# A change to a kernel

A Trainium2 kernel in raw Bass. Each change is traced through the code before it is run; then its result is given, and at the end why.

## The inputs

From the reference program:

~~~python
kernel_name = 'mk_vit_tower_cls_d2_tok_img1024_r4_97586e'
~~~

The reference program's inputs, by name, type and shape:

~~~text
x: float32 [8, 256, 256, 1]
cls_tok: float32 [1, 1, 256]
L0_tok_Wa: float32 [1024, 1]
L0_tok_ba: float32 [1]
L0_tok_Wd1: float32 [3072, 3]
L0_tok_bd1: float32 [3]
L0_tok_Wd2: float32 [12288, 3]
L0_tok_bd2: float32 [3]
L0_tok_Wd3: float32 [49152, 3]
L0_tok_bd3: float32 [3]
L0_attn_Wq: float32 [256, 256]
L0_attn_bq: float32 [256]
L0_attn_Wk: float32 [256, 256]
L0_attn_bk: float32 [256]
L0_attn_Wv: float32 [256, 256]
L0_attn_bv: float32 [256]
L0_attn_Wo: float32 [256, 256]
L0_attn_bo: float32 [256]
L0_ffn_wg: float32 [256, 8]
L0_ffn_W1: float32 [8, 256, 1024]
L0_ffn_b1: float32 [8, 1024]
L0_ffn_W2: float32 [8, 1024, 256]
L0_ffn_b2: float32 [8, 256]
L1_attn_Wq: float32 [256, 512]
L1_attn_Wkv: float32 [256, 1024]
L1_attn_Wo: float32 [512, 256]
L1_attn_bo: float32 [256]
L1_attn_rel_emb: float32 [32, 8]
L1_ffn_w1: float32 [256, 1024]
L1_ffn_b1: float32 [1024]
L1_ffn_w2: float32 [1024, 256]
L1_ffn_b2: float32 [256]
~~~

## The kernel

This version passes the check below. Parts that the changes do not touch are left out, as marked.

~~~python
from contextlib import ExitStack
import numpy as np
import concourse.bass as bass
from concourse import mybir
ALU = mybir.AluOpType
ACT = mybir.ActivationFunctionType
AX = mybir.AxisListType
F32 = mybir.dt.float32
F32R = mybir.dt.float32r
I32 = mybir.dt.int32
U32 = mybir.dt.uint32
P = 128
B = 8
ROWS = 256
D = 256
# ... lines 16 to 18 left out
TPB = ROWS // P
NT = B * TPB
# ... lines 21 to 29 left out
MR = -(-CAP // MT)
SLOTS = E * CAP
FAR = 1 << 20
H1 = 8
HD1 = 64
INNER = H1 * HD1
KI = INNER // P
# ... lines 37 to 40 left out
MATS = {}
def _columns(spec):
    at = 0
# ... lines 44 to 50 left out
def _shape_constants():
    f = np.float32
    m = np.zeros((P, N_MATS), f)
    def put(name, a):
        at, n = MATS[name]
# ... lines 56 to 74 left out
    after = np.zeros((P, B, B))
# ... lines 76 to 81 left out
    before = np.zeros((B, NT, E))
# ... lines 83 to 112 left out
def vit_tower_kernel(nc, dram, out):
    ctx = ExitStack()
    with ctx:
        def sem(name):
            return ctx.enter_context(nc.semaphore(name))
        def sb(name, shape, dt=F32, scope=ctx):
            return scope.enter_context(nc.sbuf_tensor(name, shape, dt))
# ... lines 120 to 123 left out
        bank = [ctx.enter_context(nc.psum_tensor(f"bank{i}", [P, 512], F32)) for i in range(3)]
        kvbank = ctx.enter_context(nc.psum_tensor("kvbank", [P, 2, 512], F32))
        bank += [ctx.enter_context(nc.psum_tensor(f"bank{i}", [P, 512], F32)) for i in range(3, 6)]
        mats = sb("mats", [P, N_MATS])
        def mat(name, parts=P):
            at, n = MATS[name]
            return mats[0:parts, at:at + n]
        ident, ones = mat("ident"), mat("ones")
        hrow = sb("hrow", [P, NT, D])
        hcls = sb("hcls", [B, D])
# ... lines 134 to 149 left out
        bias_rev = nc.dram_tensor("bias_rev", [H1, 2 * ROWS], F32, kind="Internal").ap()
# ... lines 151 to 166 left out
        def high(engine, x, to):
            return (engine.copy if engine is nc.scalar else engine.tensor_copy)(to, x)
        def low_part(engine, x, of, to):
            return engine.tensor_tensor(to, x, of.bitcast(F32), ALU.subtract)
# ... lines 171 to 414 left out
                    ins = nc.tensor.transpose(bank[3][:, B * k:B * k + B], xc0[:, P * k:P * k + P], mat("ident", B)[:, 0:B])
# ... lines 416 to 448 left out
        scope = ExitStack()
# ... lines 450 to 486 left out
        with nc.Block() as block:
            @block.sync
            def _(sp):
# ... lines 490 to 497 left out
                for t in range(TPB):
                    n, at = 1 + P * (t + 1), (1 + P) * t
                    rows = bass.AP(tensor=bias_rev.tensor, offset=ROWS - P * t - P, ap=[[1, P], [2 * ROWS, H1], [1, n]])
# ... lines 501 to 555 left out
            def _(dve):
# ... lines 557 to 567 left out
                def norm0(b, slot):
                    for t in range(TPB):
                        at = bass.ds(b * TPB + t, 1)
# ... lines 571 to 577 left out
                def rotate(b, slot, first):
# ... lines 579 to 581 left out
                    for m in range(KD):
                        cols = slice(ROWS * m, ROWS * m + ROWS)
# ... lines 584 to 594 left out
                def residual(b, slot):
# ... lines 596 to 610 left out
                    for t in range(TPB):
                        at = bass.ds(b * TPB + t, 1)
# ... lines 613 to 619 left out
                def image(b, slot, first, last):
# ... lines 621 to 627 left out
                    nc.vector.tensor_tensor(vtkm[:, :, :], bank[3][:, 0:D].rearrange("p (g n) -> p g n", g=KD),
                                            mat("blocks").rearrange("p (g n) -> p g n", g=KD), ALU.mult).then_inc(s["vtk_ready"], 1)
# ... lines 630 to 636 left out
            def _(act):
                def evac_xt(b, slot, early):
# ... lines 639 to 641 left out
                    nc.scalar.copy(xt0[slot][:, :, :], bank[0][:, :].rearrange("p (k n) -> p k n", k=KD)).then_inc(s["xt_ready"], 1)
                def evac_expert_rows(b):
                    act.wait_ge(s["x1t_ps"], b + 2)
                    nc.scalar.copy(x1t[:, :, :], bank[0][:, :].rearrange("p (k n) -> p k n", k=KD)).then_inc(s["x1t_ready"], 1)
                    act.wait_ge(s["lg_ps"], b + 1)
                    nc.scalar.copy(logits[:, tiles(b), :], bank[0][:, 0:TPB * E].rearrange("p (t e) -> p t e", t=TPB)).then_inc(s["lg_done"], 1)
                evac_xt(0, 0, True)
                act.wait_ge(s["nh"], 2)
                def image(b, slot, first, last):
# ... lines 651 to 655 left out
                    nc.scalar.copy(gs[:, :, :], bank[4][:, :].rearrange("p (g n) -> p g n", g=KD)).then_inc(s["g_ready"], 1)
# ... lines 657 to 659 left out
                    nc.scalar.copy(clsrow[0:1, bass.ds(b, 1), :].rearrange("p o d -> p (o d)"), bank[3][0:1, D:2 * D]).then_inc(s["cls_copied"], 1)
# ... lines 661 to 663 left out
            def _(pe):
# ... lines 665 to 671 left out
                nc.tensor.matmul(bank[1][0:H1, :], emb[:, :], hot[:, :], start=True, stop=True).then_inc(bias["brev_ps"], 1)
# ... lines 673 to 767 left out
        with nc.Block() as block:
# ... lines 769 to 788 left out
            def _(dve):
                dve.wait_ge(s["cls_in"], 16 * B)
                dve.wait_ge(s["hcb"], 1)
                nc.vector.tensor_tensor(hcls[:, :], clsatt[:, :], hcb[:, :], ALU.add).then_inc(s["hcls"], 1)
                dve.wait_ge(s["hcls"], 1)
                nc.vector.bn_stats(statc[:, :], hcls[:, :]).then_inc(s["stat"], 1)
# ... lines 795 to 799 left out
                nc.vector.tensor_scalar(xcls[:, :], hcls[:, :], mvc[:, 0:1], rstdc[:, 0:1], ALU.subtract, ALU.mult).then_inc(s["xcls"], 1)
# ... lines 801 to 808 left out
                nc.vector.tensor_tensor(wt2[:, :, :], oh[:, :, :], mat("order").rearrange("p (t e) -> p t e", e=E), ALU.mult).then_inc(s["oh_w"], 1)
# ... lines 810 to 814 left out
                nc.vector.tensor_tensor(ohcm[:, :, :], rep(oh[0:B, NT, :], 1, NT), mat("before", B).rearrange("p (t e) -> p t e", e=E), ALU.mult).then_inc(s["cls_m"], 1)
# ... lines 816 to 824 left out
                nc.vector.tensor_tensor(wt2[:, :, :], rk[:, :, :], oh[:, :, :], ALU.mult).then_inc(s["step"], 1)
# ... lines 826 to 828 left out
                nc.vector.tensor_tensor(rk[:, :, :], rk[:, :, :], oh[:, :, :], ALU.mult).then_inc(s["step"], 1)
# ... lines 830 to 833 left out
                nc.vector.tensor_scalar(mx, valid, -float(FAR), float(FAR), ALU.mult, ALU.add).then_inc(s["step"], 1)
# ... lines 835 to 840 left out
                nc.vector.tensor_tensor(back_pairs[:, :, 1, :], by_tile(prob), by_tile(valid), ALU.mult).then_inc(s["idx"], 1)
                nc.vector.tensor_scalar(back_cls[:, 0:1].bitcast(U32), slot[0:B, NT:NTC], float(SLOTS - 1), 0.0, ALU.min, ALU.max).then_inc(s["idx"], 1)
                nc.vector.tensor_tensor(back_cls[:, 1:2], prob[0:B, NT:NTC], valid[0:B, NT:NTC], ALU.mult).then_inc(s["idx"], 1)
                dve.wait_ge(w1_high, 1)
                low_part(nc.vector, w1[:, :, :], w1h[0][:, :, :], w1l[0][:, :, :]).then_inc(w1_low, 1)
                dve.wait_ge(w2_high, 1)
                low_part(nc.vector, w2[:, :, :], w2h[0][:, :, :], w2l[0][:, :, :]).then_inc(w2_low, 1)
            @block.scalar
            def _(act):
                for h in range(H1):
                    act.wait_ge(bias["flip_ps"], h + 1)
                    nc.scalar.copy(toeplitz[:, h, :], bank[4 + h % 2][:, 0:SCOLS]).then_inc(bias["flip_out"], 1)
                act.wait_ge(s["xct_ps"], 1)
                nc.scalar.copy(x1ct[:, :, :], bank[0][:, 0:KD * B].rearrange("p (k b) -> p k b", k=KD)).then_inc(s["xct"], 1)
                act.wait_ge(s["lg_ps"], 1)
                nc.scalar.copy(logits[0:B, NT, :], bank[1][0:B, 0:E]).then_inc(s["lg"], 1)
# ... lines 857 to 859 left out
                high(nc.scalar, w1[:, :, :], w1h[0][:, :, :]).then_inc(w1_high, 1)
                act.wait_ge(w2_in, 16)
                high(nc.scalar, w2[:, :, :], w2h[0][:, :, :]).then_inc(w2_high, 1)
# ... lines 863 to 871 left out
                    ins = nc.tensor.transpose(bank[0][:, B * k:B * k + B], xcls[:, P * k:P * k + P], mat("ident", B)[:, 0:B])
# ... lines 873 to 896 left out
        hpairs, hrow = hrow, xrow
        yrow = hpairs
        in_order = sem("in_order")
        scope = ExitStack()
# ... lines 901 to 932 left out
        with nc.Block() as block:
            @block.sync
            def _(sp):
# ... lines 936 to 940 left out
                def rows_in_order():
                    with nc.allow_non_contiguous_dma(reason="a row is a kilobyte"):
                        for t in range(TPB):
                            for r in range(2):
                                some = slice(P // 2 * t, P // 2 * t + P // 2)
                                sp.dma_start(hrow[r:P:2, t:NT:TPB, :], hpairs[some, r:NT:TPB, :]).then_inc(in_order, 16)
# ... lines 947 to 972 left out
            def _(pool):
                def expert(e, slot, use, first, last):
                    if not last:
                        for w, wh, wl, w_high, w_low in ((w1, w1h, w1l, w1_high, w1_low), (w2, w2h, w2l, w2_high, w2_low)):
                            pool.wait_ge(w_high, e + 2)
                            low_part(nc.gpsimd, w[:, :, :], wh[1 - slot][:, :, :], wl[1 - slot][:, :, :]).then_inc(w_low, 1)
                    else:
                        w, parts = attn1_weights[0]
                        pool.wait_ge(l1_high, 1)
                        low_part(nc.gpsimd, w, parts[0], parts[1]).then_inc(l1_low, 1)
                per_expert(pool, expert)
            @block.vector
            def _(dve):
# ... lines 986 to 996 left out
                def expert(e, slot, use, first, last):
                    for m in range(KF + 1):
                        if m < KF:
                            dve.wait_ge(s["gelu"], e * KF + m + 1)
                            high(nc.vector, hraw[:, m % RING, :], hth[:, m, :]).then_inc(s["hth"], 1)
                        if m:
                            dve.wait_ge(s["hth"], e * KF + m)
                            low_part(nc.vector, hraw[:, (m - 1) % RING, :], hth[:, m - 1, :], htl[:, m - 1, :]).then_inc(s["htl"], 1)
                    if not last:
                        rows_low(e + 1)
                    else:
                        for i in (1, 2):
                            w, parts = attn1_weights[i]
                            dve.wait_ge(l1_high, i + 1)
                            low_part(nc.vector, w, parts[0], parts[1]).then_inc(l1_low, 1)
# ... lines 1012 to 1019 left out
            def _(act):
# ... lines 1021 to 1027 left out
                def expert(e, slot, use, first, last):
                    for m in range(KF):
# ... lines 1030 to 1032 left out
                        nc.scalar.activation(hraw[:, m % RING, :], kvbank[:, m % 2, 0:MT * MR], ACT.Gelu, bias=b1t[:, bass.ds(e * KF + m, 1)]).then_inc(s["gelu"], 1)
                    if not last:
                        rows_high(e + 1)
                        for w, wh, w_in, w_high in ((w1, w1h, w1_in, w1_high), (w2, w2h, w2_in, w2_high)):
                            act.wait_ge(w_in, 16 * e + 32)
                            high(nc.scalar, w[:, :, :], wh[1 - slot][:, :, :]).then_inc(w_high, 1)
                    else:
                        act.wait_ge(l1_in, 16 * 4)
                        act.wait_ge(s["y_ps"], E - 1)
                        for w, parts in attn1_weights:
                            high(nc.scalar, w, parts[0]).then_inc(l1_high, 1)
                per_expert(act, expert)
            @block.tensor
            def _(pe):
# ... lines 1047 to 1050 left out
                            ins = nc.tensor.transpose(bank[k][:, MR * t:MR * t + MR], xe[slot][:, t, P * k:P * k + P], mat("ident", MR)[:, 0:MR])
                    ins.then_inc(s["xet_ps"], 1)
                pe.wait_ge(s["b_in"], 32)
                nc.tensor.transpose(bank[5][:, 0:E * KF], b1rows[:, :], mat("ident", E * KF)[:, 0:E * KF]).then_inc(s["b1_ps"], 1)
                turn_rows(0, 0, 1)
                def expert(e, slot, use, first, last):
                    pe.wait_ge(w1_low, e + 1)
                    pe.wait_ge(s["xel"], e + 1)
                    for m in range(KF):
                        if not (first and m < 2):
                            pe.wait_ge(s["gelu"], e * KF + m - 1)
                        for k in range(KD):
                            cols = slice(P * m, P * m + P)
# ... lines 1064 to 1071 left out
                    for t in range(MT):
                        o = bank[3][0:MR, D * t:D * t + D] if t < 2 else bank[4][0:MR, 0:D]
                        rows = slice(MR * t, MR * t + MR)
# ... lines 1075 to 1105 left out
        def statistics3(dve, p):
            for t in range(TP):
                nc.vector.bn_stats(stat3[:, t, :], hrow[:, TP * p + t, :]).then_inc(f["stat"], 1)
# ... lines 1109 to 1134 left out
        def rows_high3(act, p):
            act.wait_ge(f["x_ps"], p + 1)
            for k in range(KD):
                ins = high(nc.scalar, turned3(p, k), x3h[p % 2][:, k, :])
            ins.then_inc(f["xh"], 1)
        def rows_low3(dve, p):
            dve.wait_ge(f["xh"], p + 1)
            for k in range(KD):
                ins = low_part(nc.vector, turned3(p, k), x3h[p % 2][:, k, :], x3l[p % 2][:, k, :])
            ins.then_inc(f["xl"], 1)
        gath = [sem(f"gathered{t}") for t in range(NTC)]
        scope = ExitStack()
# ... lines 1147 to 1152 left out
        varc2 = sb("varc2", [B, 1], scope=scope)
        rstdc2 = sb("rstdc2", [B, 1], scope=scope)
        xc2 = sb("xc2", [B, D], scope=scope)
# ... lines 1156 to 1168 stand in the diff
        vrow = [sb(f"vrow_{i}", [P, TPB, INNER], scope=scope) for i in range(2)]
        sx = [sb(f"sx_{i}", [P, SCOLS], scope=scope) for i in range(2)]
        low = sb("low", [P, 2, TPB], scope=scope)
# ... lines 1172 to 1178 stand in the diff
        names = ("xn2 x2t_ps x2h x2l x2c pick qk_ps even_out odd_out s_ps smax p_done inv norm pt_ps pt_even pt_odd pv "
                 "oth ot wo_ps hb h_done").split()
        s = {n: sem("b_" + n) for n in names}
# ... lines 1182 to 1188 left out
        BIAS_ROWS = (0, 32)
        turned_at = (1, 2 + P, 2 + 2 * P)
        def both(parts, *at):
            return [p[at] for p in parts]
        def unit_out(slot, u):
            kind, m = UNIT[u]
            if kind == "v":
                return vrow[slot][:, m, :], kvbank[:, u % 2, :]
            return qk[slot][:, m if kind == "q" else KI + m, :], kvbank[:, u % 2, 0:POS]
        def attended(c):
            return bank[5][:, ROWS * (c % 2):ROWS * (c % 2) + ROWS]
        with nc.Block() as block:
# ... lines 1201 to 1207 left out
            def _(pool):
                def fetch(t):
                    b, half = divmod(t, TPB)
                    at = back[:, half, 0, b:b + 1].bitcast(U32)
                    nc.gpsimd.indirect_dma_start(yrow[:, t, :], None, ybuf[:, :], bass.IndirectOffsetOnAxis(at, 0)).then_inc(gath[t], 16)
                def picked(slot, column):
                    nc.gpsimd.tensor_copy(pick[slot][:, :], column.broadcast_to([P, P])).then_inc(s["pick"], 1)
                nc.gpsimd.indirect_dma_start(xcls[:, :], None, ybuf[:, :], bass.IndirectOffsetOnAxis(back_cls[:, 0:1].bitcast(U32), 0)).then_inc(gath[NT], 16)
                for t in range(2 * TPB):
# ... lines 1217 to 1225 stand in the diff
                pool.wait_ge(g["var"], 1)
                nc.gpsimd.tensor_tensor(rstdc2[:, :], varc2[:, :], nh2[0:B, 0:1], ALU.pow).then_inc(g["rstd"], 1)
                def deviations(n, t0, t1):
                    pool.wait_ge(g["aggr"], t1)
# ... lines 1230 to 1236 stand in the diff
                    fetch(t)
                nc.gpsimd.tensor_tensor(hcb2[:, :], hcls[:, :], bo1[0:B, :], ALU.add).then_inc(g["hcb"], 1)
# ... lines 1239 to 1242 left out
                def cls_column(b, slot):
                    nc.gpsimd.tensor_copy(x2h[slot][:, :, 0:1], x2cth[:, :, bass.ds(b, 1)])
                    nc.gpsimd.tensor_copy(x2l[slot][:, :, 0:1], x2ctl[:, :, bass.ds(b, 1)]).then_inc(s["x2c"], 1)
                    picked(slot, minus[:, bass.ds(b, 1)])
                def image(b, slot, first, last):
# ... lines 1248 to 1251 left out
                    pool.wait_ge(s["xn2"], b + 1)
                    nc.gpsimd.tensor_tensor(hrow[:, tiles(b), :], hrow[:, tiles(b), :], rep(bo1[:, :], 1, TPB), ALU.add).then_inc(s["hb"], 1)
# ... lines 1254 to 1258 left out
                    if last:
# ... lines 1260 to 1270 left out
                        low_part(nc.gpsimd, w1[:, :, :], up_w[0], up_w[1]).then_inc(f["w_low"], 1)
                        deviations3(pool, 1)
                per_image(pool, image)
            @block.vector
            def _(dve):
# ... lines 1276 to 1282 stand in the diff
                    dve.wait_ge(s["x2h"], b + 1)
                    low_part(nc.vector, bank[0][:, :].rearrange("p (k n) -> p k n", k=KD), x2h[slot][:, :, 1:POS], x2l[slot][:, :, 1:POS]).then_inc(s["x2l"], 1)
# ... lines 1285 to 1288 left out
                def scores(b, c, first):
                    for i in range(2):
                        h = 2 * c + i
                        used = [] if first and c == 0 else [(s["p_done"], H1 * b + h - 1)]
                        waits_apart(dve, (s["s_ps"], H1 * b + h + 1), *used)
                        for t in range(TPB):
                            at, n = tile_at[t], 1 + P * (t + 1)
                            ins = nc.vector.tensor_tensor_reduce(sx[i][:, at:at + n], bank[1 + i][:, at:at + n], toeplitz[:, h, at:at + n],
                                                                 -0.125, 3e38, ALU.add, ALU.min, low[:, i, t:t + 1])
                        ins.then_inc(s["smax"], 1)
                def normalise(b, slot, c):
                    pair = slice(2 * c, 2 * c + 2)
                    dve.wait_ge(s["p_done"], H1 * b + 2 * c + 2)
                    nc.vector.reciprocal(inv[slot][:, :, pair], total[slot][:, :, pair]).then_inc(s["inv"], 1)
                    dve.wait_ge(s["inv"], KI * b + c + 1)
                    for h in (2 * c, 2 * c + 1):
                        for t in range(TPB):
                            keys = prob[:, h, tile_at[t] + 1:tile_at[t] + 1 + P * (t + 1)]
                            ins = nc.vector.tensor_scalar(keys, keys, inv[slot][:, t, h:h + 1], None, ALU.mult)
                        ins.then_inc(s["norm"], 1)
# ... lines 1309 to 1317 stand in the diff
                                                   ALU.add, ALU.subtract).then_inc(s["ot"], 1)
                def residual(b):
                    dve.wait_ge(s["wo_ps"], b + 1)
                    dve.wait_ge(s["hb"], b + 1)
                    nc.vector.tensor_tensor(hrow[:, tiles(b), :], bank[0][:, :].rearrange("p (t d) -> p t d", t=TPB),
                                            hrow[:, tiles(b), :], ALU.add).then_inc(s["h_done"], 1)
                def take(t):
                    dve.wait_ge(gath[t], 16)
                    nc.vector.scalar_tensor_tensor(hrow[:, t, :], yrow[:, t, :], back[:, t % TPB, 1, t // TPB:t // TPB + 1], hrow[:, t, :], ALU.mult, ALU.add).then_inc(g["h2"], 1)
                    dve.wait_ge(g["h2"], t + 1)
# ... lines 1328 to 1333 stand in the diff
                nc.vector.bn_stats(stat2[0:B, NT, :], hcls[:, :]).then_inc(g["statc"], 1)
                dve.wait_ge(g["statc"], 1)
# ... lines 1336 to 1340 left out
                nc.vector.tensor_scalar(xc2[:, :], hcls[:, :], mvc2[:, 0:1], rstdc2[:, 0:1], ALU.subtract, ALU.mult).then_inc(g["xc"], 1)
# ... lines 1342 to 1346 left out
                low_part(nc.vector, turned, x2cth[:, :, :], x2ctl[:, :, :]).then_inc(g["xctl"], 1)
                for at in (POS, 0):
                    ins = low_part(nc.vector, turned[:, :, 0:1], x2h[0][:, :, at:at + 1], x2l[0][:, :, at:at + 1])
                ins.then_inc(g["xctl"], 1)
                rows_low(0, 0)
# ... lines 1352 to 1359 stand in the diff
                normalise(0, 0, 0)
                even_unit(0, 0, 4)
# ... lines 1362 to 1364 left out
                nc.vector.tensor_tensor(hcls[:, :], bank[5][0:B, 0:D], hcb2[:, :], ALU.add).then_inc(g["hcls"], 1)
# ... lines 1366 to 1368 left out
                def beside_last(c):
                    if c == 0:
                        statistics3(dve, 0)
                        nc.vector.bn_stats(statc3[:, :], hcls[:, :]).then_inc(f["statc"], 1)
                        dve.wait_ge(f["statc"], 1)
                        nc.vector.bn_aggr(mvc3[:, :], statc3[:, :]).then_inc(f["aggrc"], 1)
                    elif c == 1:
# ... lines 1376 to 1378 left out
                        nc.vector.tensor_scalar(xc3[:, :], hcls[:, :], mvc3[:, 0:1], rstdc3[:, 0:1], ALU.subtract, ALU.mult).then_inc(f["xc"], 1)
                    elif c == 2:
                        statistics3(dve, 1)
                        rows_low3(dve, 0)
                    else:
                        normalise3(dve, 1)
                        dve.wait_ge(f["b_high"], 1)
                        lows = slice(BIAS_ROWS[1], BIAS_ROWS[1] + 1)
                        low_part(nc.vector, bias_in[lows, :], biases[lows, :], biases[lows, :]).then_inc(f["bias"], 1)
                        dve.wait_ge(f["xch"], 1)
                        low_part(nc.vector, kvbank[:, 0, 0:KD * B].rearrange("p (k b) -> p k b", k=KD), x3ch[:, :, :], x3cl[:, :, :]).then_inc(f["xcl"], 1)
                def image(b, slot, first, last):
                    for c in range(KI):
                        if c + 1 < KI:
# ... lines 1393 to 1405 stand in the diff
                        if c == 2 and not last:
                            even_unit(b + 1, 1 - slot, 0)
                        turned_even(b, c, first)
                        if c + 1 < KI:
# ... lines 1410 to 1415 stand in the diff
                                even_unit(b, slot, 8)
                        elif c == 1 and not last:
                            even_unit(b, slot, 8)
                            rows_low(b + 1, 1 - slot)
                        elif c == 2 and not last:
                            even_unit(b + 1, 1 - slot, 2)
                        elif c == 3 and not last:
# ... lines 1423 to 1432 left out
                out_low(B - 1, (B - 1) % 2, KI - 1)
                residual(B - 1)
            @block.scalar
            def _(act):
                def rows_t(b, slot):
                    act.wait_ge(s["x2t_ps"], b + 1)
                    nc.scalar.copy(x2h[slot][:, :, 1:POS], bank[0][:, :].rearrange("p (k n) -> p k n", k=KD)).then_inc(s["x2h"], 1)
                def odd_unit(b, slot, u):
                    act.wait_ge(s["qk_ps"], UNITS * b + u + 1)
                    to, of = unit_out(slot, u)
                    nc.scalar.copy(to, of).then_inc(s["odd_out"], 1)
                def exponents(b, slot, c, first):
                    for i in range(2):
                        h = 2 * c + i
                        act.wait_ge(s["smax"], H1 * b + h + 1)
                        if not first:
                            act.wait_ge(s["pt_ps"], H1 * b + h + 1 - H1)
                        for t in range(TPB):
                            at, n = tile_at[t], 1 + P * (t + 1)
                            ins = nc.scalar.activation(prob[:, h, at:at + n], sx[i][:, at:at + n], ACT.Exp, bias=low[:, i, t:t + 1],
                                                       scale=-1.0, accum_out=total[slot][:, t, h:h + 1])
                        ins.then_inc(s["p_done"], 1)
# ... lines 1455 to 1463 stand in the diff
                act.wait_ge(g["xct_ps"], 1)
                turned = bank[1][:, 0:KD * B].rearrange("p (k b) -> p k b", k=KD)
                high(nc.scalar, turned, x2cth[:, :, :]).then_inc(g["xct"], 1)
                for at in (POS, 0):
                    ins = high(nc.scalar, turned[:, :, 0:1], x2h[0][:, :, at:at + 1])
                ins.then_inc(g["xct"], 1)
                rows_t(0, 0)
                odd_unit(0, 0, 1)
# ... lines 1472 to 1478 stand in the diff
                exponents(0, 0, 0, True)
# ... lines 1480 to 1489 stand in the diff
                            exponents(b + 1, 1 - slot, 0, False)
                        if c == 0:
                            odd_unit(b, slot, 5)
# ... lines 1493 to 1498 stand in the diff
                                odd_unit(b, slot, 9)
                        elif c == 1 and not last:
                            odd_unit(b, slot, 9)
                            rows_t(b + 1, 1 - slot)
                        if last and c in (1, 2):
                            act.wait_ge(w1_in, 16 * (E + 1))
                            high(nc.scalar, w1[:, c - 1, :], up_w[0][:, c - 1, :]).then_inc(f["w_high"], 1)
                        if last and c == 2:
                            rows_high3(act, 0)
                        if last and c == 3:
                            act.wait_ge(f["xc_ps"], 1)
                            high(nc.scalar, kvbank[:, 0, 0:KD * B].rearrange("p (k b) -> p k b", k=KD), x3ch[:, :, :]).then_inc(f["xch"], 1)
                per_image(act, image)
                out_high(B - 1, (B - 1) % 2, KI - 1)
            @block.tensor
            def _(pe):
                def turn_rows(b, slot):
# ... lines 1516 to 1522 stand in the diff
                    if not (first and u < 2):
                        pe.wait_ge(s["odd_out" if u % 2 else "even_out"], HALF * b + u // 2)
                    x = (x2h[slot], x2l[slot])
                    if kind == "v":
                        pe.wait_ge(s["pick"], b + 1)
                        at = 1 + P * m
# ... lines 1529 to 1536 stand in the diff
                            ins = product(kvbank[:, u % 2, 0:EVEN], w, both(x, slice(0, P), k, slice(0, EVEN)), k == 0, k == KD - 1)
                    ins.then_inc(s["qk_ps"], 1)
                def scores(b, slot, c, first):
                    pe.wait_ge(s["even_out"], HALF * b + QK_OUT[c])
                    pe.wait_ge(s["odd_out"], HALF * b + QK_OUT[c])
                    if not (first and c == 0):
                        pe.wait_ge(s["smax"], H1 * b + 2 * c)
                    for t in range(TPB):
                        at, n = tile_at[t], 1 + P * (t + 1)
                        for i in range(2):
                            rows = slice(HD1 * i, HD1 * i + HD1)
                            ins = nc.tensor.matmul(bank[1 + i][:, at:at + n], qk[slot][rows, c, 1 + P * t:1 + P * t + P],
                                                   qk[slot][rows, KI + c, 0:n], start=True, stop=True)
                            if t == TPB - 1:
                                ins.then_inc(s["s_ps"], 1)
                def turn_probs(b, c, first):
                    for i, copied in enumerate(("pt_even", "pt_odd")):
                        h = 2 * c + i
                        pe.wait_ge(s["norm"], H1 * b + h + 1)
                        if not (first and c == 0):
                            pe.wait_ge(s[copied], KI * b + c)
                        for j, at in enumerate(turned_at):
                            ins = nc.tensor.transpose(bank[3 + i][:, P * j:P * j + P], prob[:, h, at:at + P], ident)
                        ins.then_inc(s["pt_ps"], 1)
                def weighted(b, slot, c, first):
                    if c == 0:
                        pe.wait_ge(s["even_out"], HALF * b + V_OUT)
                        pe.wait_ge(s["odd_out"], HALF * b + V_OUT)
                    if not (first and c < 2):
                        pe.wait_ge(s["ot"], KI * b + c - 1)
                    pe.wait_ge(s["pt_even"], KI * b + c + 1)
                    pe.wait_ge(s["pt_odd"], KI * b + c + 1)
# ... lines 1569 to 1579 stand in the diff
                        for c in range(KI):
                            cols = slice(INNER // 2 * (c % 2), INNER // 2 * (c % 2) + D)
                            ins = product(bank[0][:, D * t:D * t + D], both((oth[slot], otl[slot]), slice(0, P), c, slice(P * t, P * t + P)),
                                          both(wo, slice(0, P), c // 2, cols), c == 0, c == KI - 1)
                    ins.then_inc(s["wo_ps"], 1)
                pe.wait_ge(g["xc"], 1)
                for k in range(KD):
                    ins = nc.tensor.transpose(bank[1][:, B * k:B * k + B], xc2[:, P * k:P * k + P], mat("ident", B)[:, 0:B])
# ... lines 1588 to 1595 left out
                for k in range(KD):
                    ins = product(bank[3][0:B, :], both((x2cth, x2ctl), slice(0, P), k, slice(0, B)),
                                  both(wkv, slice(0, P), k, slice(INNER, 2 * INNER)), k == 0, k == KD - 1)
# ... lines 1599 to 1602 left out
                pe.wait_ge(g["oc"], 1)
                for k in range(KI):
                    ins = nc.tensor.transpose(bank[4][:, B * k:B * k + B], oc[:, P * k:P * k + P], mat("ident", B)[:, 0:B])
                ins.then_inc(g["oct_ps"], 1)
                pe.wait_ge(g["ocl"], 1)
                unit(0, 0, 4, True)
                pe.wait_ge(g["oct"], 1)
                for k in range(KI):
                    ins = nc.tensor.matmul(bank[5][0:B, 0:D], oct_[:, k, :], wo1[:, k, :], start=(k == 0), stop=(k == KI - 1))
                ins.then_inc(g["oo_ps"], 1)
                def image(b, slot, first, last):
                    for c in range(KI):
                        if c + 1 < KI:
                            scores(b, slot, c + 1, False)
                        elif not last:
# ... lines 1618 to 1620 left out
                        elif c == 1 and not first:
                            project(b - 1, 1 - slot)
                        elif c == 2 and not last:
# ... lines 1624 to 1626 left out
                            unit(b + 1, 1 - slot, 1, False)
                        elif c == 3 and not last:
                            unit(b + 1, 1 - slot, 3, False)
# ... lines 1630 to 1635 stand in the diff
                            if last:
                                unit(b, slot, 8, False)
                                unit(b, slot, 9, False)
                        elif c == 1 and not last:
# ... lines 1640 to 1642 left out
                                pe.wait_ge(s["h_done"], b)
                            turn_rows(b + 1, 1 - slot)
                        elif c == 2 and not last:
# ... lines 1646 to 1654 stand in the diff
                            for k in range(KD):
# ... lines 1656 to 1661 stand in the diff
        scope = ExitStack()
        x3h.append(sb("x3h_1", [P, KD, W], F32R, scope=scope))
        x3l.append(sb("x3l_1", [P, KD, W], F32R, scope=scope))
# ... lines 1665 to 1699 left out
        with nc.Block() as block:
            @block.sync
            def _(sp):
                for p in range(NP):
                    for i in range(2):
                        sp.wait_ge(s["h_out"], rows_out(2 * p + i))
                        b = 2 * p + i
                        sp.dma_start(out[b, 1:POS, :].rearrange("(t p) d -> p t d", p=P), hrow[:, TPB * b:TPB * b + TPB, :]).then_inc(out_stored, 16)
                    if p == 1:
                        sp.wait_ge(s["h_out"], 5)
                        sp.dma_start(out[:, 0, :], hcls[:, :]).then_inc(out_stored, 16)
# ... lines 1711 to 1716 left out
            def _(dve):
# ... lines 1718 to 1726 left out
                def right(k):
                    dve.wait_ge(s["part"], k.done())
                    dve.wait_ge(s["gl"], k.done(2))
                    nc.vector.scalar_tensor_tensor(k.gr, k.part, -PART_ONE, k.gr, ALU.add, ALU.mult).then_inc(s["right"], 1)
                def left(k):
                    dve.wait_ge(s["part"], k.done())
                    dve.wait_ge(s["gl"], k.done(2))
                    nc.vector.scalar_tensor_tensor(k.gl, k.part, -PART_ONE - 1.0, k.gl, ALU.add, ALU.mult).then_inc(s["left"], 1)
# ... lines 1735 to 1748 left out
                def store(p, i):
                    n = 2 * p + i
                    at = TPB * n
                    dve.wait_ge(s["z"], TPB * n + TPB)
                    nc.vector.scalar_tensor_tensor(hrow[:, at:at + TPB, :], z[i][:, :, :], -ROUND, hrow[:, at:at + TPB, :], ALU.add, ALU.add).then_inc(s["h_out"], 1)
                for c in range(N_ROWS + 3):
# ... lines 1755 to 1778 left out
                    if c < N_ROWS:
# ... lines 1780 to 1788 left out
                        if c == CLS_DOWN + 3:
                            dve.wait_ge(s["zc"], 1)
                            nc.vector.scalar_tensor_tensor(hcls[:, :], zc[:, :], -ROUND, hcls[:, :], ALU.add, ALU.add).then_inc(s["h_out"], 1)
# ... lines 1792 to 1794 left out
            def _(act):
                def round_in(k):
# ... lines 1797 to 1801 left out
                    else:
                        act.wait_ge(s["h_ps"], k.c + 1)
                        nc.scalar.activation(k.hq, kvbank[:, k.c % 2, :], ACT.Identity, bias=shift[:, 2:3]).then_inc(s["hq"], 1)
# ... lines 1805 to 1836 left out
            def _(pe):
                def up(c):
                    p, m = divmod(c, KF)
                    cols = slice(P * m, P * m + P)
# ... lines 1841 to 1849 left out
                def up_cls():
                    for m in range(KF):
                        cols = slice(P * m, P * m + P)
# ... lines 1853 to 1908 left out
~~~

## The check

Each version is built for the chip and then run in the instruction-level simulator with its race detector on. The run must end, and the outputs must be finite and agree with the reference within bounds. A version can fail by a data race, a semaphore race, a deadlock, NaN or inf, wrong values, a read of memory that it has not written, or a refusal by the build. The simulator fills memory that was never written with NaN and refuses most reads of bytes that still belong to an earlier tile.

## Change 1, to the kernel above

~~~diff
--- before.py
+++ after.py
@@ -1156,13 +1156,13 @@
         x2cth = sb("x2cth", [P, KD, B], F32R, scope=scope)
         x2ctl = sb("x2ctl", [P, KD, B], F32R, scope=scope)
         oc = sb("oc", [B, INNER], scope=scope)
-        och = sb("och", [P, INNER], F32R, scope=scope)
-        ocl = sb("ocl", [P, INNER], F32R, scope=scope)
+        ocr = sb("ocr", [P, INNER], F32R, scope=scope)
+        LOW_AT = 32
         oct_ = sb("oct", [P, KI, B], scope=scope)
         minus = sb("minus", [P, B], scope=scope)
         hcb2 = sb("hcb2", [B, D], scope=scope)
         g = {n: sem("g_" + n) for n in "h2 h2c stat statc aggr aggrc var rstd nh minus xc xct_ps xct xctl oc_ps oc oc_zero och ocl oct_ps oct oo_ps hcb hcls".split()}
-        xn2 = [sb(f"xn2_{i}", [P, TPB, D], scope=scope) for i in range(2)]
+        xn2 = sb("xn2", [P, TPB, D], scope=scope)
         x2h = [sb(f"x2h_{i}", [P, KD, EVEN], F32R, scope=scope) for i in range(2)]
         x2l = [sb(f"x2l_{i}", [P, KD, EVEN], F32R, scope=scope) for i in range(2)]
         qk = [sb(f"qk_{i}", [P, 2 * KI, POS], scope=scope) for i in range(2)]
@@ -1172,7 +1172,7 @@
         prob = sb("prob", [P, H1, SCOLS], scope=scope)
         total = [sb(f"total_{i}", [P, TPB, H1], scope=scope) for i in range(2)]
         inv = [sb(f"inv_{i}", [P, TPB, H1], scope=scope) for i in range(2)]
-        pt = [sb(f"pt_{i}", [P, 3 * P], scope=scope) for i in range(2)]
+        pt = [[sb(f"pt_{i}{j}", [P, 3 * P], scope=scope) for j in range(2)] for i in range(2)]
         oth = [sb(f"oth_{i}", [P, KI, ROWS], F32R, scope=scope) for i in range(2)]
         otl = [sb(f"otl_{i}", [P, KI, ROWS], F32R, scope=scope) for i in range(2)]
         pick = [sb(f"pick_{i}", [P, P], F32R, scope=scope) for i in range(2)]
@@ -1217,9 +1217,7 @@
                     fetch(t)
                 nc.gpsimd.memset(nh2[:, :], -0.5).then_inc(g["nh"], 1)
                 nc.gpsimd.memset(bias_in[:, :], 0.0).then_inc(f["b_zero"], 1)
-                nc.gpsimd.tensor_scalar(minus[:, :], ident[:, 0:B], -1.0, None, ALU.mult).then_inc(g["minus"], 1)
-                nc.gpsimd.memset(och[:, :].bitcast(F32), 0.0).then_inc(g["oc_zero"], 1)
-                nc.gpsimd.memset(ocl[:, :].bitcast(F32), 0.0).then_inc(g["oc_zero"], 1)
+                nc.gpsimd.memset(ocr[:, :].bitcast(F32), 0.0).then_inc(g["oc_zero"], 1)
                 pool.wait_ge(g["nh"], 1)
                 pool.wait_ge(g["aggrc"], 1)
                 nc.gpsimd.tensor_scalar(varc2[:, :], mvc2[:, 1:2], EPS, None, ALU.add).then_inc(g["var"], 1)
@@ -1230,7 +1228,7 @@
                     nc.gpsimd.tensor_scalar(var2[:, t0:t1], mv2[:, t0:t1, 1], EPS, None, ALU.add).then_inc(g["var"], 1)
                     pool.wait_ge(g["var"], n)
                     nc.gpsimd.tensor_tensor(rstd2[:, t0:t1], var2[:, t0:t1], nh2[:, t0:t1], ALU.pow).then_inc(g["rstd"], 1)
-                pool.wait_ge(g["minus"], 1)
+                pool.wait_ge(g["minus"], 2)
                 picked(0, minus[:, 0:1])
                 deviations(2, 0, TPB)
                 for t in range(2 * TPB, NT):
@@ -1276,7 +1274,7 @@
                 def norm2(b, slot):
                     for t in range(TPB):
                         at = bass.ds(b * TPB + t, 1)
-                        ins = nc.vector.tensor_scalar(xn2[slot][:, t, :], hrow[:, at, :].rearrange("p o d -> p (o d)"),
+                        ins = nc.vector.tensor_scalar(xn2[:, t, :], hrow[:, at, :].rearrange("p o d -> p (o d)"),
                                                       mv2[:, at, 0:1].rearrange("p o d -> p (o d)"), rstd2[:, at], ALU.subtract, ALU.mult)
                     ins.then_inc(s["xn2"], 1)
                 def rows_low(b, slot):
@@ -1309,9 +1307,9 @@
                 def turned_even(b, c, first):
                     h = 2 * c
                     dve.wait_ge(s["pt_ps"], H1 * b + h + 1)
-                    if not (first and c == 0):
-                        dve.wait_ge(s["pv"], H1 * b + h)
-                    nc.vector.tensor_copy(pt[0][:, :], bank[3][:, 0:3 * P]).then_inc(s["pt_even"], 1)
+                    if not (first and c < 2):
+                        dve.wait_ge(s["pv"], H1 * b + h - 2)
+                    nc.vector.tensor_copy(pt[0][c % 2][:, :], bank[3][:, 0:3 * P]).then_inc(s["pt_even"], 1)
                 def out_low(b, slot, c):
                     dve.wait_ge(s["oth"], KI * b + c + 1)
                     nc.vector.scalar_tensor_tensor(otl[slot][:, c, :], attended(c), oct_[:, c, bass.ds(b, 1)], oth[slot][:, c, :].bitcast(F32),
@@ -1328,6 +1326,10 @@
                     nc.vector.bn_stats(stat2[:, t, :], hrow[:, t, :]).then_inc(g["stat"], 1)
                     dve.wait_ge(g["stat"], t + 1)
                     nc.vector.bn_aggr(mv2[:, t, :], stat2[:, t, :]).then_inc(g["aggr"], 1)
+                nc.vector.tensor_scalar(minus[:, :], ident[:, 0:B], -1.0, None, ALU.mult).then_inc(g["minus"], 1)
+                dve.wait_ge(g["minus"], 1)
+                lows = slice(LOW_AT, LOW_AT + B)
+                nc.vector.tensor_scalar(minus[lows, :], ident[lows, lows], -1.0, None, ALU.mult).then_inc(g["minus"], 1)
                 dve.wait_ge(gath[NT], 16)
                 nc.vector.scalar_tensor_tensor(hcls[:, :], xcls[:, :], back_cls[:, 1:2], hcls[:, :], ALU.mult, ALU.add).then_inc(g["h2c"], 1)
                 dve.wait_ge(g["h2c"], 1)
@@ -1352,8 +1354,7 @@
                 take(TPB)
                 even_unit(0, 0, 0)
                 dve.wait_ge(g["och"], 1)
-                dve.wait_ge(g["oc_zero"], 2)
-                low_part(nc.vector, oc[:, :], och[0:B, :], ocl[0:B, :]).then_inc(g["ocl"], 1)
+                low_part(nc.vector, oc[:, :], ocr[0:B, :], ocr[LOW_AT:LOW_AT + B, :]).then_inc(g["ocl"], 1)
                 even_unit(0, 0, 2)
                 take(TPB + 1)
                 scores(0, 0, True)
@@ -1393,13 +1394,8 @@
                             scores(b, c + 1, False)
                         elif not last:
                             scores(b + 1, 0, False)
-                        if c:
-                            out_low(b, slot, c - 1)
-                        elif not first:
-                            out_low(b - 1, 1 - slot, KI - 1)
                         if c == 0 and not last:
-                            if not first:
-                                dve.wait_ge(s["x2t_ps"], b)
+                            dve.wait_ge(s["x2t_ps"], b + 1)
                             norm2(b + 1, 1 - slot)
                         if c == 1 and not first:
                             residual(b - 1)
@@ -1410,6 +1406,10 @@
                             normalise(b, slot, c + 1)
                         elif not last:
                             normalise(b + 1, 1 - slot, 0)
+                        if c:
+                            out_low(b, slot, c - 1)
+                        elif not first:
+                            out_low(b - 1, 1 - slot, KI - 1)
                         if c == 0:
                             even_unit(b, slot, 6)
                             if last:
@@ -1455,9 +1455,9 @@
                 def turned_odd(b, c, first):
                     h = 2 * c + 1
                     act.wait_ge(s["pt_ps"], H1 * b + h + 1)
-                    if not (first and c == 0):
-                        act.wait_ge(s["pv"], H1 * b + h - 1)
-                    nc.scalar.copy(pt[1][:, :], bank[4][:, 0:3 * P]).then_inc(s["pt_odd"], 1)
+                    if not (first and c < 2):
+                        act.wait_ge(s["pv"], H1 * b + h - 3)
+                    nc.scalar.copy(pt[1][c % 2][:, :], bank[4][:, 0:3 * P]).then_inc(s["pt_odd"], 1)
                 def out_high(b, slot, c):
                     act.wait_ge(s["pv"], H1 * b + 2 * c + 2)
                     nc.scalar.activation(oth[slot][:, c, :], attended(c), ACT.Identity, bias=oct_[:, c, bass.ds(b, 1)]).then_inc(s["oth"], 1)
@@ -1472,7 +1472,7 @@
                 act.wait_ge(g["oc_ps"], 1)
                 nc.scalar.copy(oc[:, :], bank[3][0:B, :]).then_inc(g["oc"], 1)
                 act.wait_ge(g["oc_zero"], 1)
-                high(nc.scalar, bank[3][0:B, :], och[0:B, :]).then_inc(g["och"], 1)
+                high(nc.scalar, bank[3][0:B, :], ocr[0:B, :]).then_inc(g["och"], 1)
                 odd_unit(0, 0, 3)
                 act.wait_ge(g["oct_ps"], 1)
                 nc.scalar.copy(oct_[:, :, :], bank[4][:, 0:KI * B].rearrange("p (k b) -> p k b", k=KI)).then_inc(g["oct"], 1)
@@ -1480,10 +1480,6 @@
                 act.wait_ge(g["oct"], 1)
                 def image(b, slot, first, last):
                     for c in range(KI):
-                        if c:
-                            out_high(b, slot, c - 1)
-                        elif not first:
-                            out_high(b - 1, 1 - slot, KI - 1)
                         if c + 1 < KI:
                             exponents(b, slot, c + 1, first)
                         elif not last:
@@ -1493,6 +1489,10 @@
                         elif c > 1 and not last:
                             odd_unit(b + 1, 1 - slot, 2 * c - 3)
                         turned_odd(b, c, first)
+                        if c:
+                            out_high(b, slot, c - 1)
+                        elif not first:
+                            out_high(b - 1, 1 - slot, KI - 1)
                         if c == 0:
                             odd_unit(b, slot, 7)
                             if last:
@@ -1516,7 +1516,7 @@
                     pe.wait_ge(s["xn2"], b + 1)
                     for k in range(KD):
                         for t in range(TPB):
-                            ins = nc.tensor.transpose(bank[0][:, ROWS * k + P * t:ROWS * k + P * t + P], xn2[slot][:, t, P * k:P * k + P], ident)
+                            ins = nc.tensor.transpose(bank[0][:, ROWS * k + P * t:ROWS * k + P * t + P], xn2[:, t, P * k:P * k + P], ident)
                     ins.then_inc(s["x2t_ps"], 1)
                 def unit(b, slot, u, first):
                     kind, m = UNIT[u]
@@ -1529,8 +1529,7 @@
                         for k in range(KD):
                             product(kvbank[:, u % 2, :], both(x, slice(0, P), k, slice(at, at + P)),
                                     both(wkv, slice(0, P), k, slice(INNER, 2 * INNER)), k == 0, False)
-                        nc.tensor.matmul(kvbank[:, u % 2, :], pick[slot][:, :], ocl[:, :], start=False, stop=False)
-                        ins = nc.tensor.matmul(kvbank[:, u % 2, :], pick[slot][:, :], och[:, :], start=False, stop=True)
+                        ins = nc.tensor.matmul(kvbank[:, u % 2, :], pick[slot][:, :], ocr[:, :], start=False, stop=True)
                     else:
                         for k in range(KD):
                             w = both(wq if kind == "q" else wkv, slice(0, P), k, slice(P * m, P * m + P))
@@ -1569,11 +1568,11 @@
                     for i in range(2):
                         rows = slice(HD1 * i, HD1 * i + HD1)
                         cols = slice(P * c + HD1 * i, P * c + HD1 * i + HD1)
-                        nc.tensor.matmul(attended(c)[rows, :], vrow[slot][:, 0, cols], pt[i][:, 0:ROWS], start=True, stop=False)
+                        nc.tensor.matmul(attended(c)[rows, :], vrow[slot][:, 0, cols], pt[i][c % 2][:, 0:ROWS], start=True, stop=False)
                     for i in range(2):
                         rows = slice(HD1 * i, HD1 * i + HD1)
                         cols = slice(P * c + HD1 * i, P * c + HD1 * i + HD1)
-                        nc.tensor.matmul(attended(c)[rows, P:ROWS], vrow[slot][:, 1, cols], pt[i][:, ROWS:ROWS + P], start=False, stop=True).then_inc(s["pv"], 1)
+                        nc.tensor.matmul(attended(c)[rows, P:ROWS], vrow[slot][:, 1, cols], pt[i][c % 2][:, ROWS:ROWS + P], start=False, stop=True).then_inc(s["pv"], 1)
                 def project(b, slot):
                     pe.wait_ge(s["ot"], KI * b + KI)
                     for t in range(TPB):
@@ -1630,6 +1629,12 @@
                         if last and c == 2:
                             turn_rows3(pe, 0)
                         turn_probs(b, c, first)
+                        if first and c == 1:
+                            pe.wait_ge(g["hcls"], 1)
+                        if c:
+                            weighted(b, slot, c - 1, first)
+                        elif not first:
+                            weighted(b - 1, 1 - slot, KI - 1, False)
                         if c == 0:
                             unit(b, slot, 6, False)
                             unit(b, slot, 7, False)
@@ -1646,9 +1651,6 @@
                             unit(b + 1, 1 - slot, 2, False)
                         elif c == 3 and not last:
                             unit(b + 1, 1 - slot, 4, False)
-                        if first and c == 0:
-                            pe.wait_ge(g["hcls"], 1)
-                        weighted(b, slot, c, first)
                         if last and c == 3:
                             pe.wait_ge(f["xl"], 1)
                             pe.wait_ge(f["xc"], 1)
@@ -1656,6 +1658,7 @@
                                 ins = nc.tensor.transpose(kvbank[:, 0, B * k:B * k + B], xc3[:, P * k:P * k + P], mat("ident", B)[:, 0:B])
                             ins.then_inc(f["xc_ps"], 1)
                 per_image(pe, image)
+                weighted(B - 1, (B - 1) % 2, KI - 1, False)
                 pe.wait_ge(s["h_done"], B - 1)
                 project(B - 1, (B - 1) % 2)
         scope.close()
~~~

### Trace

1. The diff, hunk by hunk.
- Tiles: `och`/`ocl` become one `ocr` [P, 512]; `LOW_AT = 32`; `xn2` becomes one tile; `pt` becomes four tiles `pt[i][c % 2]`.
- Pool: the `minus` write and one memset leave; `oc_zero` now gets one increment; pool waits `minus` 2.
- DVE: `norm2` uses the single `xn2`; `turned_even` has a new `pv` wait; `minus` is written in two parts; `low_part` goes into `ocr[32:40]`; the `oc_zero` wait is dropped; `norm2` waits `x2t_ps` b+1; `out_low` moves behind `turned_even` and `normalise`.
- ACT: `turned_odd` has a new wait; `high` writes `ocr[0:B]`; `out_high` moves behind `turned_odd`.
- PE: one `ocr` matmul replaces two; `weighted` uses `pt[i][c % 2]`, runs one iteration late, and has a final call after `per_image`.

2. Space. `och`/`ocl` to `ocr` frees 2048 bytes per partition, `xn2` frees 2048, `pt` adds 2 × 1536 = 3072. The net is 1024 bytes fewer.

3. Is `ocr` filled before use, and is the sum right? Pool's memset covers all 128 rows. ACT waits `oc_zero` 1 and writes rows 0..7, incrementing `och`. DVE waits `och` 1, so it is behind the memset through ACT, and writes rows 32..39. Both inputs of that subtract, `oc` and `ocr[0:B]`, start in quadrant 0, so the Trainium skill's two-input quadrant hang does not arise; only the output starts elsewhere. Column b of `minus` holds -1 at rows b and 32+b, so `pick` gives -(high + low) for image b. PE waits `ocl` before `unit(0, 0, 4, True)`. This holds.

4. Is `minus` ordered? DVE writes all rows (1), waits 1, rewrites rows 32..39 from `ident[lows, lows]` (2). Pool waits 2 before `picked(0, ...)`. DVE issues both before the class statistics whose `aggrc` pool needs, and pool needs no `minus` earlier. No cycle, and one engine makes both increments.

5. Single `xn2`. `norm2(b + 1)` at c = 0 waits `x2t_ps` b+1, which is `turn_rows(0..b)` complete. For b = 0 that is 1, from the turn before the images; for b = 3 it is 4, from image 2 at c = 1. The overwrite is closed.

6. The `pt` slots. Each `weighted` increments `pv` twice, so after (b, c) it is 8b + 2c + 2. `turned_even(b, c)` waits 8b + 2c - 2, and `turned_odd` waits 8b + (2c + 1) - 3, the same number: both matmuls of c-2, the last user of that slot. At b = 1, c = 0 it is 6, `weighted(0, 2)`. KI = 4 is even, so parity carries over images. Right.

7. Does the lag deadlock? PE at iteration c: `turn_probs(c)` needs `normalise(c)` from DVE iteration c-1; `weighted(c - 1)` needs the copies of c-1 and `ot` of c-3. DVE `out_low(c - 1)` needs `oth`, which needs `pv` of `weighted(c - 1)`, issued in the same PE iteration behind `turn_probs(c)`. `project(b - 1)` at c = 1 needs `out_low(b - 1, 3)` from iteration 0, fed by `weighted(b - 1, 3)` in iteration 0. No cycle in the printed lines. `vrow` of image b-1 is refilled only after units 4 and 5 of b+1, which PE issues after `weighted(b - 1, 3)`. The `hcls` wait still stands before the first `weighted`, so the class read of `bank[5]` is over.

8. What now orders `weighted(c)` against the readers of `attended(c - 1)`? `attended` returns halves of `bank[5]`, a [P, 512] F32 tensor: 2048 bytes, one bank. Half c%2 is written while `out_high(c - 1)` and `out_low(c - 1)` read the other half, in the same quadrants. The Trainium skill's PSUM page says that two engines on one bank and quadrant collide even at disjoint columns.

9. Before the change, DVE ran `out_low(c - 1)` ahead of `turned_even(c)`, and ACT ran `out_high(c - 1)` ahead of `turned_odd(c)`. `weighted(c)` waits `pt_even` and `pt_odd` at KI*b + c + 1, so those waits put it behind both reads. The wait `pe.wait_ge(s["ot"], KI * b + c - 1)` by itself covers only `out_low(c - 2)`.

10. After the change both copies come first, so `pt_even`/`pt_odd` of c no longer imply the reads of c-1. Other waits at c = 1 in a middle image: PE's `scores(3)` needs `even_out` up to QK_OUT[3], possibly unit 8, which DVE evacuates behind `out_low(0)`; the table is left out. That could cover one trip.

11. The last image, c = 3, b = B-1 has nothing like it. PE iteration 3: no `scores`, `turn_probs(3)`, `weighted(2)`, then waits `f["xl"]` (DVE `rows_low3(0)` in `beside_last` 2) and `f["xc"]` (`beside_last` 1), KD transposes into `kvbank`, then the final `weighted(B - 1, 1, 3, False)`. Its waits: `ot` ≥ 4b + 2, meaning `out_low(1)`; `pt_even` and `pt_odd` ≥ 4b + 4. ACT iteration 3: `turned_odd(3)` raises `pt_odd` to 4b + 4, then `out_high(2)` reads half 0 of `bank[5]`, needing only `pv` of `weighted(2)`.

12. So the completion that admits `weighted(3)` into half 1 also stands directly ahead of ACT's read of half 0. `out_low(2)` follows on DVE and is equally uncovered, since `f["xl"]` and `f["xc"]` come from earlier work. The placement of `beside_last` is left out, but cases 1 and 2 depend on neither read: `xl` needs `xh` from ACT's iteration 2. PE writes `bank[5]` while ACT or DVE reads it, with no semaphore between.

13. Bytes themselves stay right: the halves are disjoint, and `start=True` clears only bits of a finished half, so values would not be the first symptom.

14. Forecast: the `ocr`, `minus`, `xn2` and `pt` changes close. The delay of `weighted`, with the outs moved behind the copies, removes the only ordering between PE's writes and the other engines' reads in `bank[5]`, and the last image's schedule places them side by side. A PSUM bank conflict reported by the race detector is the expected first failure; the remaining doubt is whether the detector judges that bank as a whole.

Verdict before the run: it fails with a data race (chance of passing: 30 in 100).

### Result

The version failed with a data race.

~~~text
PsumBankConflict: PSUM bank conflict (core 0): PE WRITE(bank5) and the earlier DVE READ(bank5) both use PSUM bank 7, partitions 0-31, and nothing orders them: the earlier instruction is DVE instruction #687 and engine PE is only synchronized with DVE instructions through #686.
Prior Instruction I-3145 : DVE TensorScalarPtr wait:S[b_oth]>=2 out=[dt.float32r@otl_0_set+256:[[1024, 128], [1, 256]]] in=[dt.float32@bank5_set+256:[[512, 128], [1, 256]], dt.float32@oct_set+8:[[32, 128], [1, 1]], dt.float32@oth_0_set+256:[[1024, 128], [1, 256]]] op0=AluOpType.add reverse0=False op1=AluOpType.subtract reverse1=False apply_transpose=False is_tensor_scalar_addr=False is_scalar_tensor_tensor=True is_tensor_tensor_scan=False negate_second_output=False  update:S[b_ot]++1
Current Instruction I-4451 :  PE Matmult wait:S[b_pt_odd]>=3 out=[dt.float32@bank5_set:[[512, 64], [1, 256]]] in=[dt.float32@pt_00_set:[[384, 128], [1, 256]], dt.float32@vrow_0_set+256:[[1024, 128], [1, 64]]] start_tensor_calc=True stop_tensor_calc=False tile_size=(128, 64) tile_position=(0, 0) 
~~~

## Trying a fix

Steps 8 to 10 found it. DVE #687 (b_oth>=2, bank5+256) is `out_low(0, 0, 1)`; the PE Matmult (pt_odd>=3, vrow_0, pt_00) is `weighted(0, 0, 2, True)`, whose `ot` wait counts 1. It needs `ot` at KI * b + c, which also covers ACT through `oth`.

~~~diff
--- before.py
+++ after.py
@@ -1562,6 +1562,6 @@
                         pe.wait_ge(s["even_out"], HALF * b + V_OUT)
                         pe.wait_ge(s["odd_out"], HALF * b + V_OUT)
-                    if not (first and c < 2):
-                        pe.wait_ge(s["ot"], KI * b + c - 1)
+                    if not (first and c == 0):
+                        pe.wait_ge(s["ot"], KI * b + c)
                     pe.wait_ge(s["pt_even"], KI * b + c + 1)
                     pe.wait_ge(s["pt_odd"], KI * b + c + 1)
~~~

`weighted(c)` now follows `out_low(c - 1)`, and through its `oth` wait `out_high(c - 1)`, in every image and in the final call. The awaited `out_low(c - 1)` needs only `pv` of `weighted(c - 1)`, one PE iteration earlier, and DVE reaches it behind work that PE has already fed, so no cycle appears. No space is added. The remaining risk is a second fault in the one-iteration lag or in left-out lines that this conflict hid. Chance of passing: 85 in 100.

The patched version passed the check.

The run confirms that the new `ot` count orders the uses of `bank5` that the check follows; the patched version was not run on a chip. The patch cures the fault and keeps the one-iteration lag. It gives up the overlap of `weighted(c)` with the reads of c - 1. The forecast's "needs only `pv`" is false: `out_low(c - 1)` waits `oth`, which ACT raises in `out_high(c - 1)`, behind `turned_odd(c)` and the wait for `pv`. No other printed place needs the same mending.

## Why change 1 failed

The deciding rule is the Trainium skill's PSUM page: two engines on one bank and quadrant must be ordered, even in disjoint columns. Before the change, both reads of c - 1 stood ahead of the copies that `weighted(c)` awaits, so program order on DVE and ACT protected them. By that page a chip raises `PSUM_COLLISION`, and colliding reads mostly return wrong data, if the two overlap in time.

The trace in hindsight. Steps 8 to 10 decided it. Steps 11 and 12 placed the conflict in the last image at c = 3; the message meets it in image 0 at c = 2, by the same mechanism.

Step 13, "Bytes themselves stay right", is false for a chip, where the colliding reads can return wrong data. Step 14, "removes the only ordering", is too wide: the `ot` wait still ordered reads up to c - 2. The counts in steps 2, 5, 6 and 11 hold on recount.

Step 10 rested on the left-out QK_OUT, and step 7 said that it covered the printed lines alone; the patched version ended without a deadlock. The failing run settles the doubt of step 14: the detector reports disjoint columns of one bank where both engines use the same partitions.

To carry over. When a PSUM evacuation is moved behind another increment on its engine, recount each wait of the next writer to the same bank and quadrant, including writers of the other columns, because a wait that implied the read by program order may no longer do so.
